# A change to a kernel

A Trainium2 kernel in raw Bass. Each change is traced through the code before it is run; then its result is given, and at the end why.

## The inputs

From the reference program:

~~~python
kernel_name = 'mk_seq_postln_d1_jaxref_r8_2f11e6'
_drawn_inputs = setup_inputs
def setup_inputs(seed: int=0):
    np.random.seed(seed)
    _w = jnp.asarray
    def _L0_attn_setup():
        import jax, jax.numpy as jnp
        import numpy as np
        EMBED = 128
        WIN = 128
        NUM_HEADS = 16
        HQ = 16
        HKV = 4
        HEAD_DIM = EMBED // NUM_HEADS
        G = HQ // HKV
        key = jax.random.key(seed)
        k = jax.random.split(key, 5)
        B, S = (1, 256)
        x = jax.random.normal(k[0], (B, S, EMBED), dtype=jnp.float32)
        Wq = jax.random.normal(k[1], (HQ * HEAD_DIM, EMBED), dtype=jnp.float32) * 0.02
        Wk = jax.random.normal(k[2], (HKV * HEAD_DIM, EMBED), dtype=jnp.float32) * 0.02
        Wv = jax.random.normal(k[3], (HKV * HEAD_DIM, EMBED), dtype=jnp.float32) * 0.02
        Wo = jax.random.normal(k[4], (EMBED, HQ * HEAD_DIM), dtype=jnp.float32) * 0.02
        return {'x': x, 'Wq': Wq, 'Wk': Wk, 'Wv': Wv, 'Wo': Wo}
    _L0_attn_in = _L0_attn_setup()
    def _L0_ffn_setup():
        import jax, jax.numpy as jnp
        import numpy as np
        TOP_K = 2
        key = jax.random.key(seed)
        ks = jax.random.split(key, 5)
        B, T, D, E, F = (2, 256, 128, 8, 256)
        scale_d = 1.0 / np.sqrt(D)
        scale_f = 1.0 / np.sqrt(F)
        return {'x': jax.random.normal(ks[0], (B, T, D), jnp.float32), 'kernel_router_DE': jax.random.normal(ks[1], (D, E), jnp.float32) * scale_d, 'kernel_gating_EDF': jax.random.normal(ks[2], (E, D, F), jnp.float32) * scale_d, 'kernel_up_EDF': jax.random.normal(ks[3], (E, D, F), jnp.float32) * scale_d, 'kernel_down_EFD': jax.random.normal(ks[4], (E, F, D), jnp.float32) * scale_f}
    _L0_ffn_in = _L0_ffn_setup()
    _d = {'L0_attn_x': _L0_attn_in['x'], 'L0_attn_Wq': _L0_attn_in['Wq'], 'L0_attn_Wk': _L0_attn_in['Wk'], 'L0_attn_Wv': _L0_attn_in['Wv'], 'L0_attn_Wo': _L0_attn_in['Wo'], 'L0_ffn_kernel_router_DE': _L0_ffn_in['kernel_router_DE'], 'L0_ffn_kernel_gating_EDF': _L0_ffn_in['kernel_gating_EDF'], 'L0_ffn_kernel_up_EDF': _L0_ffn_in['kernel_up_EDF'], 'L0_ffn_kernel_down_EFD': _L0_ffn_in['kernel_down_EFD']}
    _x0 = _d['L0_attn_x']
    _d['L0_attn_x'] = jax.random.normal(jax.random.fold_in(jax.random.key(seed), 1), (2, 2048, 128), dtype=_x0.dtype)
    del _x0
    return _d
def setup_inputs(seed=0):
    import zlib
    import numpy as np
    out = dict(_drawn_inputs(seed))
    spreads = {}
    factors = {'L0_attn_Wq': 8.0, 'L0_attn_Wk': 8.0, 'L0_attn_Wv': 2.886}
    for name, (base, spread) in spreads.items():
        noise = np.random.default_rng([zlib.crc32(name.encode()), seed]).standard_normal(out[name].shape)
        drawn = base * np.exp(spread * noise) if base else spread * noise
        out[name] = jnp.asarray(drawn.astype(out[name].dtype))
    for name, factor in factors.items():
        out[name] = (out[name] * factor).astype(out[name].dtype)
    return out
~~~

## The kernel

This version passes the check below. Parts that the changes do not touch are left out, as marked.

~~~python
from contextlib import ExitStack
import numpy as np
import concourse.bass as bass
from concourse import mybir
F32 = mybir.dt.float32
F32R = mybir.dt.float32r
BF16 = mybir.dt.bfloat16
I32 = mybir.dt.int32
ALU = mybir.AluOpType
ACT = mybir.ActivationFunctionType
AX = mybir.AxisListType
P = 128
D = 128
SEQ = 2048
NB = 2
TOK = NB * SEQ
NT = TOK // P
TPS = SEQ // P
KV, G, HD = 4, 4, 8
NR, NV = 2, 2
GT = 4 * P
NGR = TOK // GT
TC = G * P
E, F = 8, 256
FH = F // P
NH = E * FH
SCALE = 1.0 / float(np.sqrt(np.float32(HD)))
BIG = 1e30
EPS = 1e-5
RSQRT_SEED = 0x5F3759DF
KA, KB = 48, 50
RING = 8
RT_OPS = 23
RT_TILES = 8
LN2_OPS = 23
C_ID = 0
C_REV = C_ID + P
C_ADD = C_REV + E
C_DREP = C_ADD + 32
C_SEL = C_DREP + 32
C_VSEL = C_SEL + 2
C_BLK = C_VSEL + 2
C_ROW = C_BLK + 16
C_LO = C_ROW + 2
C_F32_END = C_LO + 2
C_ONEQ = C_F32_END
C_AL = C_ONEQ + P
C_AR = C_AL + 32
C_ONEK = C_AR + 32
C_BL = C_ONEK + P
C_BR = C_BL + 64
C_END = C_BR + 64
M_ONEQ, M_AL, M_AR, M_ONEK, M_BL, M_BR, M_END = (c - C_ONEQ for c in (C_ONEQ, C_AL, C_AR, C_ONEK, C_BL, C_BR, C_END))
FIRST = -2
def first_of_batch(t):
    return t % TPS == 0
def last_of_batch(t):
    return t % TPS == TPS - 1
def a_items(t):
    return [0, 1, 2, 3] + ([] if last_of_batch(t) else [4])
def b_items(t):
    return [i for i in range(5) if not (i == 0 and first_of_batch(t)) and not (i == 3 and last_of_batch(t))]
ITEMS = []
for s_ in range(FIRST, NT):
# ... lines 65 to 68 left out
AT = {it: n for n, it in enumerate(ITEMS)}
COUNT = {}
# ... lines 71 to 73 left out
N_A = sum(it[0] == "A" for it in ITEMS)
N_B = len(ITEMS) - N_A
def b_done(t):
    return COUNT["B", t, b_items(t)[-1]]
def rounds(t):
    full = [i for i in b_items(t) if i < 4]
    halves = ([] if first_of_batch(t) else [(4, 0)]) + ([] if last_of_batch(t) else [(4, 1)])
    pieces = [(i, None) for i in full] + halves
    if len(full) == 3:
        pieces = [(full[0], None), (full[1], None), (full[2], None), halves[0]]
    return [pieces[n:n + 2] for n in range(0, len(pieces), 2)]
ROUND_AT = {}
for t_ in range(NT):
    for n_ in range(len(rounds(t_))):
        ROUND_AT[t_, n_] = len(ROUND_AT) + 1
ITEM_ROUND = {}
for t_ in range(NT):
    for n_, pieces_ in enumerate(rounds(t_)):
        for i_, half_ in pieces_:
            ITEM_ROUND[t_, i_] = max(ITEM_ROUND.get((t_, i_), 0), ROUND_AT[t_, n_])
B_LIST = [it for it in ITEMS if it[0] == "B"]
def ln_group(s):
    m = (s - 5) // 4
    return m if (s - 5) % 4 == 0 and 0 <= m < NGR else None
def x_tile(s):
    t = s - 6
    return t if 0 <= t < NT else None
def lg_group(s):
    m = (s - 10) // 4
    return m if (s - 10) % 4 == 0 and 0 <= m < NGR else None
def rt_batch(s):
    m = (s - 15) // 8
    return m if (s - 15) % 8 in (0, 1) and 0 <= m < NT // RT_TILES else None
def projected(s):
    for n in range(1, NGR):
        for what, at in (("q", max(4 * n - 7, FIRST)), ("k", 4 * n - 5), ("v", 4 * n - 4)):
            if s == at:
                return n, what
    return None
TAIL_END = NT + 9
SMALL, STEP_OF = {}, {}
for s_ in range(FIRST, TAIL_END):
    if 0 <= s_ + 1 < NT:
        SMALL["nm", s_ + 1] = len(SMALL) + 1
    if x_tile(s_) is not None:
        SMALL["x1T", x_tile(s_)] = len(SMALL) + 1
    if projected(s_) is not None:
        SMALL[projected(s_)[::-1]] = len(SMALL) + 1
    if lg_group(s_) is not None:
        SMALL["lg", lg_group(s_)] = len(SMALL) + 1
    for key_ in SMALL:
        STEP_OF.setdefault(key_, s_)
def k_ready(n):
    return 5 * n + 4
def attention_moe(nc, x, xT, wq, wk, wv, wo, wr, wg, wu, wd, consts, out, q_scr):
    with ExitStack() as ctx:
        def sb(name, shape, dt=F32):
            return ctx.enter_context(nc.sbuf_tensor(name, shape, dt))
        def sem(name):
            return ctx.enter_context(nc.semaphore(name))
        cst = sb("cst", [P, C_F32_END])
        mraw = sb("mraw", [P, M_END])
        ident = cst[:, C_ID:C_ID + P]
# ... lines 137 to 141 left out
        wo_sb = sb("wo_sb", [P, D])
# ... lines 143 to 151 left out
        kt = sb("kt", [P, GT])
        q = sb("q", [P, 2, 4, TC], F32R)
        kx = sb("kx", [P, SEQ // 32, NV, 32], F32R)
        vx = sb("vx", [P, SEQ // 64, NR, 32])
        probs = sb("probs", [P, RING, NR, GT])
        mp = sb("mp", [P, 2, 2, NR, 4, NV])
        nmz = sb("nmz", [P, 2, P], F32R)
        stage = sb("stage", [4 * KV, 2, P], F32R)
        po = sb("po", [P, GT])
        rden = sb("rden", [P, P])
        attT = sb("attT", [P, P])
        st6 = sb("st6", [P, 4, 6])
        mv = sb("mv", [P, 2, 4, 2])
        nw = sb("nw", [P, 2, 3, 4])
        x1T = sb("x1T", [P, TOK])
        lgs = sb("lgs", [P, NT, E])
        rt = sb("rt", [P, 8, RT_TILES, E])
        rs = sb("rs", [P, 11, RT_TILES])
        wt = sb("wt", [P, NT, E])
        xh = sb("xh", [P, 2, GT], F32R)
# ... lines 172 to 180 left out
        pX = [ctx.enter_context(nc.psum_tensor(f"pX{i}", [P, 2, 512], F32)) for i in range(3)]
        pV = ctx.enter_context(nc.psum_tensor("pV", [P, 512], F32))
        pM = ctx.enter_context(nc.psum_tensor("pM", [P, 512], F32))
# ... lines 184 to 189 left out
        s_z = sem("s_z")
# ... lines 191 to 196 left out
        m_psum = sem("m_psum")
        m_evac = sem("m_evac")
# ... lines 199 to 212 left out
        oT_done = sem("oT_done")
        nd_psum = sem("nd_psum")
        den_done = sem("den_done")
        att_done = sem("att_done")
        y_psum = sem("y_psum")
        z_done = sem("z_done")
        st_done = sem("st_done")
        mv_done = sem("mv_done")
        ln_seed = sem("ln_seed")
        ln_ops = sem("ln_ops")
        x1_done = sem("x1_done")
# ... lines 224 to 234 left out
        s_out = sem("s_out")
        def wait(eng, s, n):
            if n > 0:
                eng.wait_ge(s, n)
        def pair(item):
            return pX[AT[item] % 3]
        def wait_pair(eng, item):
            n = AT[item] - 3
            if n >= 0:
                old = ITEMS[n]
                eng.wait_ge(a_max if old[0] == "A" else exp_done, COUNT[old])
        def tile(t):
            return z[:, t, :]
        NORMS = 12
        MOE_STEPS = {max(2 * i - 1, 0): NT + i for i in range(TAIL_END - NT)}
        block = ctx.enter_context(nc.Block())
        @block.sync
        def _(sp):
            xg = xT.rearrange("d (n t) -> d n t", t=2 * GT)
            sp.dma_start(xt[:, 0, :], xg[:, 0, :]).then_inc(xt_in, 16)
            sp.dma_start(wq_sb[:], wq).then_inc(s_wq, 16)
            sp.dma_start(wk_sb[:], wk).then_inc(s_wk, 16)
            sp.dma_start(cst[:], consts[:, 0:C_F32_END]).then_inc(s_cst, 16)
            sp.dma_start(wv_sb[:], wv).then_inc(s_wv, 16)
            sp.wait_ge(xt_in, 16)
            sp.dma_start(xt[:, 1, :], xg[:, 1, :]).then_inc(xt_in, 16)
            def queries_out(n):
                scr = q_scr[n % 2]
                wait(sp, q_in, 96 * n)
                for j, src in enumerate((qh, ql)):
                    sp.wait_ge(q_split, 2 * n + j + 1)
                    for g in range(G):
                        sp.dma_start(scr[j].rearrange("a p c g t -> (a p) c g t")[:, :, g, :],
                                     src[32 * g:32 * g + 32, :].bitcast(F32).rearrange("p (c t) -> p c t", t=32)
                                     ).then_inc(q_out, 16)
            def queries_in(n):
                scr = q_scr[n % 2]
                sp.wait_ge(q_out, 128 * (n + 1))
                if n >= 2:
                    sp.wait_ge(b_psum, b_done(4 * (n - 2) + 3))
                for j, part in enumerate((0, 1, 0)):
                    for pr in range(NR):
                        row = 64 * pr + 16 * j
                        sp.dma_start(q[row:row + 16, n % 2].bitcast(F32).rearrange("p s c -> p (s c)"),
                                     scr[part, pr].rearrange("p c g t -> p (c g t)")).then_inc(q_in, 16)
            def step(s):
                if 0 <= s + 1 < NT:
                    a = s + 1
                    sp.wait_ge(m_evac, SMALL["nm", a])
                    wait(sp, nm_in, 64 * a)
                    for v in range(KV):
                        row = 64 * (v // 2) + KA + v % 2
                        sp.dma_start(
                            q[row:row + 1, (a // 4) % 2, a % 4, :].bitcast(F32).rearrange("o (c t) -> o c t", c=4),
                            stage[4 * v:4 * v + 4, a % 2, :].bitcast(F32)).then_inc(nm_in, 16)
                for n in range(1, NGR):
                    if s == max(4 * n - 6, FIRST):
                        queries_out(n)
                    if s == (-1 if n == 1 else 4 * n - 4):
                        queries_in(n)
                    if s == 4 * n - 4 and n + 1 < NGR:
                        sp.wait_ge(m_evac, SMALL["v", n])
                        sp.wait_ge(xt_in, 16 * (n + 1))
                        sp.dma_start(xt[:, (n + 1) % 2, :], xg[:, n + 1, :]).then_inc(xt_in, 16)
                if s == FIRST:
                    sp.dma_start(wo_sb[:], wo).then_inc(s_wts, 16)
                    sp.dma_start(wr_sb[:], wr).then_inc(s_wts, 16)
                    sp.dma_start(z[:], x.rearrange("(t p) d -> p t d", p=P)).then_inc(s_z, 16)
                    sp.dma_start(wd_sb[:], wd).then_inc(s_wd, 16)
                if 2 <= s < 10 and s % 2 == 0:
                    c = (s - 2) // 2
                    wait(sp, s_split, 2 * c)
                    sp.dma_start(raw[:], (wg, wu)[c // 2][:, (c % 2) * 1024:(c % 2 + 1) * 1024]).then_inc(s_raw, 16)
            queries_out(0)
# ... lines 309 to 312 left out
            for b in range(NGR):
                sp.wait_ge(ln2_ops, b * LN2_OPS + LN2_OPS)
                sp.dma_start(out.rearrange("(t p) d -> p t d", p=P)[:, b * 4:b * 4 + 4, :],
                             z[:, b * 4:b * 4 + 4, :]).then_inc(s_out, 16)
            sp.wait_ge(s_out, 16 * NGR)
        @block.gpsimd
        def _(pool):
            pool.memset(nmz[:].bitcast(F32), 0.0).then_inc(s_zero, 1)
            pool.memset(vx[:], 0.0).then_inc(s_zero, 1)
            def spread_keys(n, v):
                c0 = (16 * n) % (SEQ // 32)
                return pool.tensor_scalar(kx[:, c0:c0 + 16, v, :], kh[:].bitcast(F32).rearrange("p (c k) -> p c k", k=32),
                                          cst[:, C_ROW + v:C_ROW + v + 1], cst[:, C_SEL + v:C_SEL + v + 1],
                                          ALU.mult, ALU.add)
            def spread_values(n):
                if n >= 4:
                    t = min(4 * (n - 4) + 4, TPS - 1)
                    pool.wait_ge(pv_done, ROUND_AT[t, len(rounds(t)) - 1])
                c0 = (8 * n) % (SEQ // 64)
                pool.tensor_tensor(
                    vx[:, c0:c0 + 8, :, 0:16], vs[:].rearrange("p c (a e) -> p c a e", a=NR),
                    cst[:, C_BLK:C_BLK + 16].rearrange("p (c a e) -> p c a e", c=1, a=1).broadcast_to([P, 8, NR, 16]),
                    ALU.mult).then_inc(v_done, 1)
            def project(n, what):
                if what == "k":
                    done = k_ready(n - 1)
                    pool.wait_ge(m_evac, SMALL["k", n])
                    pool.wait_ge(k_ops, done)
                    pool.tensor_copy(kh[:], ks[:]).then_inc(k_ops, 1)
                    pool.wait_ge(k_ops, done + 1)
                    pool.tensor_scalar(kt[:], kh[:].bitcast(F32), cst[:, C_LO:C_LO + 1], None, ALU.mult).then_inc(k_ops, 1)
                    pool.wait_ge(k_ops, done + 2)
                    pool.tensor_tensor(kh[:], ks[:], kt[:], ALU.subtract).then_inc(k_ops, 1)
                    pool.wait_ge(k_ops, done + 3)
                    if n >= 4:
                        pool.wait_ge(b_psum, b_done(min(4 * (n - 4) + 4, TPS - 1)))
                    for v in range(NV):
                        spread_keys(n, v).then_inc(k_ops, 1)
                if what == "q":
                    pool.wait_ge(m_evac, SMALL["q", n])
                    pool.wait_ge(q_out, 128 * n)
                    pool.tensor_copy(qh[:], qs[:]).then_inc(q_split, 1)
                    pool.wait_ge(q_split, 2 * n + 1)
                    pool.tensor_tensor(ql[:], qs[:], qh[:].bitcast(F32), ALU.subtract).then_inc(q_split, 1)
                if what == "v":
                    pool.wait_ge(m_evac, SMALL["v", n])
                    spread_values(n)
# ... lines 360 to 382 left out
            def split_weights(c):
                hi, lo = ((gh, gl), (uh, ul))[c // 2]
                cols = slice((c % 2) * 1024, (c % 2 + 1) * 1024)
                pool.wait_ge(s_raw, 16 * c + 16)
                pool.tensor_copy(hi[:, cols], raw[:]).then_inc(s_split, 1)
                pool.wait_ge(s_split, 2 * c + 1)
                pool.tensor_tensor(lo[:, cols], raw[:], hi[:, cols].bitcast(F32), ALU.subtract).then_inc(s_split, 1)
            def split_tokens(b):
                pool.wait_ge(m_evac, SMALL["x1T", 4 * b + 3])
                if b >= 2:
                    pool.wait_ge(u_psum, (b - 1) * NH)
                cols = x1T[:, b * GT:(b + 1) * GT]
                pool.tensor_copy(xh[:, b % 2, :], cols).then_inc(xh_done, 1)
                pool.wait_ge(xh_done, b + 1)
                pool.tensor_tensor(xl[:, b % 2, :], cols, xh[:, b % 2, :].bitcast(F32),
                                   ALU.subtract).then_inc(xl_done, 1)
            def step(s):
                if projected(s) is not None:
                    project(*projected(s))
                if ln_group(s) is not None:
                    norm(ln_group(s))
                if 3 <= s < 11 and s % 2 == 1:
                    split_weights((s - 3) // 2)
                if s in (20, 21):
                    split_tokens(s - 20)
# ... lines 408 to 412 left out
        def _(pe):
            def q_cols(t, rows, pr, a, b):
                return q[64 * pr:64 * pr + rows, (t // 4) % 2, t % 4, a * P:b * P]
            def k_cols(rows, pr, a, b):
                return kx[64 * pr:64 * pr + rows, a:b].rearrange("p c v k -> p (c v k)")
            def mask_rows(pr, a, b):
                return mask[64 * pr:64 * pr + 64, a:b]
            def scores_a(t, i):
# ... lines 421 to 439 left out
                else:
# ... lines 441 to 445 left out
                    for pr in range(NR):
                        mm = pe.matmul(bank[:, pr, 0:256].rearrange("p (a k) -> p a k", k=32),
                                       mask_rows(pr, M_ONEQ, M_ONEQ + P),
                                       mask_rows(pr, M_AR, M_AR + 32).rearrange("p (o k) -> p o k", o=1).broadcast_to([64, 8, 32]),
                                       start=False, stop=True, skip_group_check=True)
                mm.then_inc(a_psum, 1)
            def scores_b(t, i):
                item = ("B", t, i)
# ... lines 454 to 457 left out
                wait_pair(pe, item)
                def triangle(pr, a, b, cols):
                    return pe.matmul(bank[:, pr, a * P:b * P].rearrange("p (c g t) -> p c g t", g=G, t=32),
                                     mask_rows(pr, M_ONEK, M_ONEK + P),
                                     mask_rows(pr, cols, cols + 32 * (b - a)).rearrange(
                                         "p (c o t) -> p c o t", o=1, t=32).broadcast_to([64, b - a, G, 32]),
                                     start=False, stop=True, skip_group_check=True)
# ... lines 465 to 475 left out
                else:
# ... lines 477 to 482 left out
                    for pr in range(NR):
                        mm = triangle(pr, 0 if left else 2, 4 if right else 2, M_BL if left else M_BR)
                mm.then_inc(b_psum, 1)
            def values(t, n):
                first = [True, True]
                if n == 0:
                    wait(pe, att_done, t)
                    need = t if last_of_batch(t) else t + 1
                    pe.wait_ge(v_done, need // 4 + 1)
                pieces = rounds(t)[n]
                pe.wait_ge(exp_done, max(COUNT["B", t, i] for i, half in pieces))
                c = 2 * (t % TPS)
                for part, (i, half) in enumerate(pieces):
                    if half is None:
                        chunk, cols = c + i - 1, slice(0, TC)
                    else:
                        chunk, cols = (c - 2, c + 3)[half], slice(256 * half, 256 * half + 256)
                    src = probs[:, (COUNT["B", t, i] - 1) % RING]
                    for pr in range(NR):
                        row = 32 * (2 * part + pr)
                        mm = pe.matmul(pV[row:row + 32, cols], vx[:, chunk, pr, :], src[:, pr, cols],
                                       start=n == 0, stop=True, skip_group_check=True)
                mm.then_inc(pv_done, 1)
            def maxima(a):
                pe.wait_ge(nm_done, a + 1)
                return pe.matmul(pM[:, 0:P], nmz[:, a % 2, :], identr[:], start=True, stop=True,
                                 skip_group_check=True)
            def sums(t):
                pe.wait_ge(oT_done, t + 1)
                for at, cols in ((0, C_ADD), (P, C_DREP)):
                    for g in range(G):
                        mm = pe.matmul(pV[32 * g:32 * g + 32, at:at + P], cst[:, cols:cols + 32],
                                       po[:].rearrange("p (c g t) -> p c g t", c=4, g=G)[:, :, g, :], start=at == 0, stop=True, skip_group_check=True)
                mm.then_inc(nd_psum, 1)
            def output(t):
                pe.wait_ge(att_done, t + 1)
                pe.matmul(pM[:, 256:384], attT[:], wo_sb[:], start=True, stop=True,
                          skip_group_check=True).then_inc(y_psum, 1)
            def turn(t):
                pe.wait_ge(x1_done, t + 1)
                return pe.transpose(pM[:, P:2 * P], tile(t), ident)
            def logits(m):
                pe.wait_ge(m_evac, SMALL["x1T", 4 * m + 3])
                for t in range(4 * m, 4 * m + 4):
                    mm = pe.matmul(pM[:, (t % 4) * E:(t % 4 + 1) * E], x1T[:, t * P:(t + 1) * P], wr_sb[:],
                                   start=t % 4 == 0, stop=True, skip_group_check=True)
                mm.then_inc(m_psum, 1)
            def tokens(n):
                return xt[:, n % 2, :].rearrange("p (c o k) -> p c o k", o=2, k=32)[:, :, 0, :]
            def values_of(bank, n):
                for c in range(8):
                    mm = pe.matmul(bank[:, c * 32:(c + 1) * 32], xt[:, n % 2, c * P:(c + 1) * P], wv_sb[:],
                                   start=c == 0, stop=True, skip_group_check=True)
                return mm
            def project(n, what):
                pe.wait_ge(xt_in, 16 * (n + 1))
                if what == "k":
                    mm = pe.matmul(pM[:], wk_sb[:], tokens(n), start=True, stop=True, skip_group_check=True)
                elif what == "q":
                    mm = pe.matmul(pM[:], wq_sb[:], tokens(n), start=True, stop=True, skip_group_check=True)
                else:
                    mm = values_of(pM, n)
                mm.then_inc(m_psum, 1)
            def a_item(t, i):
                if 0 <= t < NT and i in a_items(t):
                    scores_a(t, i)
            def b_item(t, i):
                if 0 <= t < NT and i in b_items(t):
                    scores_b(t, i)
            def has(t):
                return 0 <= t < NT
            def step(s):
                if s == FIRST:
                    pe.wait_ge(s_const, 4)
                if s == 1:
                    pe.wait_ge(s_wts, 32)
                a_item(s + 2, 0)
                b_item(s, 0)
                if has(s - 1):
                    for n in range(1, len(rounds(s - 1))):
                        values(s - 1, n)
                if has(s + 1) or x_tile(s) is not None:
                    wait(pe, z_done, min(s - 1, NT))
                    at = SMALL["nm", s + 1] if has(s + 1) else SMALL["x1T", x_tile(s)]
                    wait(pe, m_evac, at - 1)
                if has(s + 1):
                    mm = maxima(s + 1)
                if x_tile(s) is not None:
                    mm = turn(x_tile(s))
                if has(s + 1) or x_tile(s) is not None:
                    mm.then_inc(m_psum, int(has(s + 1)) + int(x_tile(s) is not None))
                a_item(s + 2, 1)
                b_item(s, 1)
                a_item(s + 2, 2)
                if has(s - 1):
                    sums(s - 1)
                if projected(s) is not None:
                    wait(pe, m_evac, SMALL[projected(s)[::-1]] - 1)
                    project(*projected(s))
                if lg_group(s) is not None:
                    pe.wait_ge(m_evac, SMALL["lg", lg_group(s)] - 1)
                    logits(lg_group(s))
                b_item(s, 2)
                a_item(s + 2, 3)
                b_item(s, 3)
                if has(s - 1):
                    wait(pe, m_evac, max((SMALL[key] for key in SMALL if STEP_OF[key] <= s), default=0))
                    output(s - 1)
                if has(s):
                    values(s, 0)
                a_item(s + 2, 4)
                b_item(s, 4)
            pe.wait_ge(xt_in, 16)
            pe.wait_ge(s_wq, 16)
            pe.matmul(pX[0][:, 0, :], wq_sb[:], tokens(0), start=True, stop=True, skip_group_check=True).then_inc(p0_psum, 1)
            pe.wait_ge(s_wk, 16)
            pe.matmul(pX[0][:, 1, :], wk_sb[:], tokens(0), start=True, stop=True, skip_group_check=True).then_inc(p0_psum, 1)
            pe.wait_ge(s_wv, 16)
            values_of(pX[1][:, 0, :], 0).then_inc(p0_psum, 1)
            pe.wait_ge(k_ops, k_ready(0))
# ... lines 603 to 610 left out
            def gate_up(b, n):
                cols = slice(n * P, (n + 1) * P)
                def product(bank, hi, lo):
                    pe.matmul(bank, hi[:, cols], xh[:, b % 2, :], start=True, stop=False)
                    pe.matmul(bank, hi[:, cols], xl[:, b % 2, :], start=False, stop=False)
                    return pe.matmul(bank, lo[:, cols], xh[:, b % 2, :], start=False, stop=True)
                wait(pe, sg_done, b * NH + n - 1)
                wait(pe, h_done, b * NH + n - 1)
                product(pX[0][:, n % 2, :], gh, gl).then_inc(g_psum, 1)
                product(pX[1][:, n % 2, :], uh, ul).then_inc(u_psum, 1)
            def down(b, e):
                bank = pX[2][:, e % 2, :]
                wait(pe, h_done, b * NH + FH * e + FH)
                wait(pe, acc_done, b * E + e - 1)
                for t in range(4):
                    for f in range(FH):
                        n = FH * e + f
                        mm = pe.matmul(bank[:, t * P:(t + 1) * P], hid[:, n % 4, t * P:(t + 1) * P],
                                       wd_sb[:, n, :], start=f == 0, stop=f == FH - 1, skip_group_check=True)
                mm.then_inc(d_psum, 1)
            for b in range(NGR):
                pe.wait_ge(xl_done, b + 1)
# ... lines 633 to 642 left out
        def _(act):
# ... lines 644 to 651 left out
            act.activation(kx[:, 0:16, 0, :], kh[:].bitcast(F32).rearrange("p (c k) -> p c k", k=32), ACT.Identity,
                           bias=cst[:, C_SEL:C_SEL + 1], scale=cst[:, C_ROW:C_ROW + 1]).then_inc(k_ops, 1)
            act.copy(identr[:], ident).then_inc(s_const, 1)
            act.wait_ge(s_zero, 2)
            for v in range(NV):
                act.activation(vx[:, :, :, 16 + v], ident[:, 0:64].rearrange("p (c r) -> p c r", r=NR), ACT.Identity,
                               bias=cst[:, C_VSEL + v:C_VSEL + v + 1], scale=0.0).then_inc(s_const, 1)
            act.wait_ge(s_mask, 16)
            act.copy(mask[:], mraw[:]).then_inc(s_const, 1)
            def project(n, what):
                act.wait_ge(m_psum, SMALL[what, n])
                if what == "k":
                    act.wait_ge(k_ops, k_ready(n - 1))
                    act.activation(ks[:], pM[:], ACT.Copy).then_inc(m_evac, 1)
                elif what == "q":
                    act.wait_ge(q_split, 2 * n)
                    act.activation(qs[:], pM[:], ACT.Copy, scale=SCALE).then_inc(m_evac, 1)
                else:
                    act.wait_ge(v_done, n)
                    act.activation(vs[:].rearrange("p c e -> p (c e)"), pM[:, 0:256], ACT.Copy).then_inc(m_evac, 1)
            def exps(t, i):
                if not (0 <= t < NT and i in b_items(t)):
                    return
                item = ("B", t, i)
                n = COUNT[item]
                act.wait_ge(b_psum, n)
                if n > RING:
                    old = B_LIST[n - 1 - RING]
                    act.wait_ge(pv_done, ITEM_ROUND[old[1], old[2]])
                dst = probs[:, (n - 1) % RING]
                src = pair(item)
                if i == 4 and (first_of_batch(t) or last_of_batch(t)):
                    cols = slice(256, 512) if first_of_batch(t) else slice(0, 256)
                    act.activation(dst[:, :, cols], src[:, :, cols], ACT.Exp).then_inc(exp_done, 1)
                else:
                    act.activation(dst, src[:], ACT.Exp).then_inc(exp_done, 1)
            def step(s):
                exps(s, 0)
                if 0 <= s - 1 < NT:
                    act.wait_ge(pv_done, ROUND_AT[s - 1, len(rounds(s - 1)) - 1])
                    wait(act, nd_psum, s - 1)
                    act.copy(po[:], pV[:]).then_inc(oT_done, 1)
                if 0 <= s + 1 < NT:
                    a = s + 1
                    act.wait_ge(m_psum, SMALL["x1T", x_tile(s)] if x_tile(s) is not None else SMALL["nm", a])
                    wait(act, nm_in, 64 * (a - 1))
                    act.activation(stage[:, a % 2, :], pM[0:4 * KV, 0:P], ACT.Copy).then_inc(m_evac, 1)
                t = x_tile(s)
                if t is not None:
                    act.wait_ge(m_psum, SMALL["x1T", t])
                    act.copy(x1T[:, t * P:(t + 1) * P], pM[:, P:2 * P]).then_inc(m_evac, 1)
                exps(s, 1)
                if projected(s) is not None:
                    project(*projected(s))
                m = lg_group(s)
                if m is not None:
                    act.wait_ge(m_psum, SMALL["lg", m])
                    act.copy(lgs[:, 4 * m:4 * m + 4, :], pM[:, 0:4 * E].rearrange("p (t e) -> p t e", e=E)).then_inc(m_evac, 1)
                exps(s, 2)
                exps(s, 3)
                if rt_batch(s) is not None:
                    m = rt_batch(s)
                    if (s - 15) % 8 == 0:
                        act.wait_ge(rt_ops, m * RT_OPS + 2)
                        act.activation(rt[:, 1], rt[:, 0], ACT.Exp).then_inc(rt_exp, 1)
                    else:
                        act.wait_ge(rt_ops, m * RT_OPS + 17)
                        act.activation(rs[:, 7, :], rs[:, 6, :], ACT.Exp).then_inc(rt_exp, 1)
                exps(s, 4)
            for s in range(FIRST, NT):
                step(s)
            act.wait_ge(pv_done, ROUND_AT[NT - 1, 0])
            for b in range(NGR):
                for n in range(NH):
                    if b == 0 and n in MOE_STEPS:
                        step(MOE_STEPS[n])
                    if b == 0 and n == 0:
                        act.wait_ge(pv_done, len(ROUND_AT))
                    act.wait_ge(g_psum, b * NH + n + 1)
                    wait(act, h_done, b * NH + n - 1)
                    act.activation(sg[:, n % 2, :], pX[0][:, n % 2, :], ACT.Silu).then_inc(sg_done, 1)
        @block.vector
        def _(dve):
# ... lines 735 to 748 left out
            def each(v):
                return v.rearrange("p (t o) -> p t o", o=1).broadcast_to([P, RT_TILES, E])
            def rt_op(m, n):
                lg = lgs[:, m * RT_TILES:(m + 1) * RT_TILES, :]
                ls, ex, pr, eq, key, one1, one2, p2 = (rt[:, i] for i in range(8))
                mx, sm, ri, m1, km, m2, dm, e2, den, w1, w2 = (rs[:, i, :] for i in range(11))
                rev = cst[:, C_REV:C_REV + E].rearrange("p (o e) -> p o e", o=1).broadcast_to([P, RT_TILES, E])
                if n == 0:
                    dve.wait_ge(m_evac, SMALL["lg", 2 * m + 1])
                if n == 2:
                    dve.wait_ge(rt_exp, m * 2 + 1)
                if n == 17:
                    dve.wait_ge(rt_exp, m * 2 + 2)
                wait(dve, rt_ops, m * RT_OPS + n)
                def largest(dst, src):
                    return dve.tensor_reduce(dst, src, AX.X, ALU.max)
# ... lines 765 to 811 left out
            def largest_score(t, i):
                if not (0 <= t < NT and i in a_items(t)):
                    return
                item = ("A", t, i)
                src = pair(item)
                dve.wait_ge(a_psum, COUNT[item])
                if i == 0:
                    wait(dve, nm_done, t - 1)
                if i < 4:
                    c = 4 * (t % TPS)
                    n = (min(c + i + 4, SEQ // 32) - max(c + i - 4, 0)) * 32
                    dve.tensor_reduce(mp[:, t % 2, 0, :, i, :],
                                      src[:, :, 0:2 * n].rearrange("p r (c v k) -> p r v c k", v=NV, k=32),
                                      AX.XY, ALU.max).then_inc(a_max, 1)
                else:
                    dve.tensor_reduce(mp[:, t % 2, 1].rearrange("p r c v -> p r (c v)"),
                                      src[:, :, 0:256].rearrange("p r (a k) -> p r a k", k=32),
                                      AX.X, ALU.max).then_inc(a_max, 1)
            def negated(t):
                parts = 1 if last_of_batch(t) else 2
                dve.wait_ge(a_max, COUNT["A", t, a_items(t)[-1]])
                if t >= 2:
                    dve.wait_ge(m_psum, SMALL["nm", t - 2])
                dve.tensor_reduce(nmz[:, t % 2, 0:4 * KV].rearrange("p (r v c) -> p r c v", r=NR, v=NV),
                                  mp[:, t % 2, 0:parts].rearrange("p n r c v -> p r c v n"),
                                  AX.X, ALU.max, negate=True).then_inc(nm_done, 1)
            def step(s):
                t, a = s - 1, s + 2
                m, half = rt_batch(s), (s - 15) % 8
                largest_score(a, 0)
                if 0 <= t - 1 < NT:
                    dve.wait_ge(st_done, t)
                    dve.bn_aggr(mv[:, ((t - 1) // 4) % 2, (t - 1) % 4, :], st6[:, (t - 1) % 4, :]).then_inc(mv_done, 1)
                largest_score(a, 1)
                g = ln_group(s)
                if g is not None:
                    y = nw[:, g % 2, 1, :]
                    dve.wait_ge(mv_done, 4 * g + 4)
                    if g >= 2:
                        dve.wait_ge(x1_done, 4 * (g - 1))
                    dve.tensor_scalar(nw[:, g % 2, 0, :], mv[:, g % 2, :, 1], EPS, None, ALU.add).then_inc(ln_seed, 1)
                    dve.wait_ge(ln_seed, 2 * g + 1)
                    dve.tensor_scalar(y.bitcast(I32), nw[:, g % 2, 0, :].bitcast(I32), -0.5, float(RSQRT_SEED),
                                      ALU.mult, ALU.add).then_inc(ln_seed, 1)
                if m is not None and half == 0:
                    for n in range(0, 2):
                        rt_op(m, n)
                largest_score(a, 2)
                if 0 <= t < NT:
                    dve.wait_ge(nd_psum, t + 1)
                    wait(dve, att_done, t)
                    dve.reciprocal(rden[:], pV[:, P:2 * P]).then_inc(den_done, 1)
                    dve.wait_ge(den_done, t + 1)
                    wait(dve, y_psum, t)
                    dve.tensor_tensor(attT[:], pV[:, 0:P], rden[:], ALU.mult).then_inc(att_done, 1)
                if m is not None and half == 1:
                    for n in range(17, RT_OPS):
                        rt_op(m, n)
                largest_score(a, 3)
                largest_score(a, 4)
                if 0 <= a < NT:
                    negated(a)
                if 0 <= t < NT:
                    if t == 0:
                        dve.wait_ge(s_z, 16)
                    dve.wait_ge(y_psum, t + 1)
                    dve.tensor_tensor(tile(t), pM[:, 256:384], tile(t), ALU.add).then_inc(z_done, 1)
                if m is not None and half == 0:
                    for n in range(2, 9):
                        rt_op(m, n)
                if 0 <= t < NT:
                    if t >= 4:
                        dve.wait_ge(mv_done, t - 3)
                    dve.wait_ge(z_done, t + 1)
                    dve.bn_stats(st6[:, t % 4, :], tile(t)).then_inc(st_done, 1)
                if m is not None and half == 0:
                    for n in range(9, 17):
                        rt_op(m, n)
            dve.wait_ge(q_split, 1)
            dve.scalar_tensor_tensor(ql[:], pX[0][:, 0, :], SCALE, qh[:].bitcast(F32), ALU.mult,
                                     ALU.subtract).then_inc(q_split, 1)
            dve.wait_ge(k_ops, 1)
            dve.wait_ge(s_cst, 16)
            dve.scalar_tensor_tensor(kh[:], kh[:].bitcast(F32), cst[:, C_LO + 1:C_LO + 2], pX[0][:, 1, :], ALU.mult,
                                     ALU.add).then_inc(k_ops, 1)
            for s in range(FIRST, NT):
                step(s)
            def hidden(b, n):
                dve.wait_ge(sg_done, b * NH + n + 1)
                dve.wait_ge(u_psum, b * NH + n + 1)
                wait(dve, d_psum, b * E + (n - 4) // 2 + 1)
                dve.tensor_tensor(hid[:, n % 4, :], sg[:, n % 2, :], pX[1][:, n % 2, :], ALU.mult).then_inc(h_done, 1)
            def accumulate(b, e):
                bank = pX[2][:, e % 2, :]
                dve.wait_ge(d_psum, b * E + e + 1)
                wait(dve, acc_done, b * E + e)
                if e == 0 and b % 2 == 0:
                    dve.wait_ge(rt_ops, (b // 2 + 1) * RT_OPS)
                for t in range(4):
                    op = dve.scalar_tensor_tensor(tile(b * 4 + t), bank[:, t * P:(t + 1) * P],
                                                  wt[:, b * 4 + t, e:e + 1], tile(b * 4 + t), ALU.mult, ALU.add)
                op.then_inc(acc_done, 1)
            def ln2_op(b, n):
                if n >= 8:
                    wait(dve, ln2_ops, b * LN2_OPS + n)
                if n < 4:
                    dve.bn_stats(st6[:, n, :], tile(b * 4 + n)).then_inc(ln2_ops, 1)
                elif n < 8:
                    dve.bn_aggr(mv[:, 0, n - 4, :], st6[:, n - 4, :]).then_inc(ln2_ops, 1)
                elif n < 19:
                    rsqrt_op(n - 8, mv[:, 0, :, 1])
                else:
                    i = n - 19
                    dve.tensor_scalar(tile(b * 4 + i), tile(b * 4 + i), mv[:, 0, i, 0:1], nw[:, 0, 1, i:i + 1],
                                      ALU.subtract, ALU.mult).then_inc(ln2_ops, 1)
            for b in range(NGR):
                for n in range(NH):
# ... lines 929 to 947 left out
            for n in range(LN2_OPS):
                if n == 0:
                    dve.wait_ge(acc_done, NGR * E)
                if n == 4:
                    dve.wait_ge(ln2_ops, (NGR - 1) * LN2_OPS + 4)
                ln2_op(NGR - 1, n)
def constants():
    cst = np.zeros((P, C_END), np.float32)
    cst[:, C_ID:C_ID + P] = np.eye(P)
    cst[:, C_REV:C_REV + E] = np.arange(E, 0, -1)
    for part in range(2):
        for pr in range(NR):
            base = 32 * (2 * part + pr)
            for v in range(NV):
                for e in range(HD):
                    cst[base + HD * v + e, C_ADD + (2 * pr + v) * HD + e] = 1.0
                    cst[base + 16 + v, C_DREP + (2 * pr + v) * HD + e] = 1.0
    for pr in range(NR):
        for v in range(NV):
            cst[64 * pr + KA + v, C_SEL + v] = 1.0
    for v in range(NV):
        cst[:, C_VSEL + v] = np.arange(P) // 32 % 2 == v
        cst[:, C_BLK + HD * v:C_BLK + HD * v + HD] = cst[:, C_VSEL + v:C_VSEL + v + 1]
    row = np.arange(P) % 64
    for v in range(NV):
        cst[:, C_ROW + v] = (row < KA) & (row // HD % 2 == v)
# ... lines 974 to 976 left out
    for pr in range(NR):
# ... lines 978 to 985 left out
def kernel(L0_attn_x, L0_attn_Wq, L0_attn_Wk, L0_attn_Wv, L0_attn_Wo, L0_ffn_kernel_router_DE,
# ... lines 987 to 1011 left out
    ins = [nc.dram_tensor(n, a.shape, mybir.dt.from_np(a.dtype), kind="ExternalInput").ap() for n, a in arrays.items()]
    out = nc.dram_tensor("out", (TOK, D), F32, kind="ExternalOutput").ap()
    q_scr = nc.dram_tensor("q_scr", (2, 2, NR, 16, GT // 32, G, 32), F32, kind="Internal").ap()
# ... lines 1015 to 1018 left out
~~~

## The check

Each version is built for the chip and then run in the instruction-level simulator with its race detector on. The run must end, and the outputs must be finite and agree with the reference within bounds. A version can fail by a data race, a semaphore race, a deadlock, NaN or inf, wrong values, a read of memory that it has not written, or a refusal by the build. The simulator fills memory that was never written with NaN and refuses most reads of bytes that still belong to an earlier tile. The race detector takes semaphore waits and drains, with what follows from them, as order. Queue order serves between TensorE's matmuls and transposes, except in the row-tile case below; on another engine it does not order a compute instruction's write after an earlier compute instruction's read, whatever the distance. It also counts as data races, when nothing orders them, two engines on one PSUM bank and 32-partition quadrant, reads included; two matmuls from different row tiles of one tiling mode into one bank and quadrant; and two Pool instructions in which different Q7 cores both read or both write the same 16 partitions, the cores being counted from each operand's start partition. A wait on an engine's compute instruction covers its earlier compute instructions. Most reads of SBUF or PSUM bytes last written under another tensor's name are refused, padding included.

## Change 1, to the kernel above

~~~diff
--- before.py
+++ after.py
@@ -36,8 +36,8 @@
 C_ID = 0
 C_REV = C_ID + P
 C_ADD = C_REV + E
-C_DREP = C_ADD + 32
-C_SEL = C_DREP + 32
+C_DEN = C_ADD + 32
+C_SEL = C_DEN + KV
 C_VSEL = C_SEL + 2
 C_BLK = C_VSEL + 2
 C_ROW = C_BLK + 16
@@ -93,24 +93,24 @@
             ITEM_ROUND[t_, i_] = max(ITEM_ROUND.get((t_, i_), 0), ROUND_AT[t_, n_])
 B_LIST = [it for it in ITEMS if it[0] == "B"]
 def ln_group(s):
-    m = (s - 5) // 4
-    return m if (s - 5) % 4 == 0 and 0 <= m < NGR else None
+    m = (s - 6) // 4
+    return m if (s - 6) % 4 == 0 and 0 <= m < NGR else None
 def x_tile(s):
-    t = s - 6
+    t = s - 7
     return t if 0 <= t < NT else None
 def lg_group(s):
-    m = (s - 10) // 4
-    return m if (s - 10) % 4 == 0 and 0 <= m < NGR else None
+    m = (s - 11) // 4
+    return m if (s - 11) % 4 == 0 and 0 <= m < NGR else None
 def rt_batch(s):
-    m = (s - 15) // 8
-    return m if (s - 15) % 8 in (0, 1) and 0 <= m < NT // RT_TILES else None
+    m = (s - 16) // 8
+    return m if (s - 16) % 8 in (0, 1) and 0 <= m < NT // RT_TILES else None
 def projected(s):
     for n in range(1, NGR):
         for what, at in (("q", max(4 * n - 7, FIRST)), ("k", 4 * n - 5), ("v", 4 * n - 4)):
             if s == at:
                 return n, what
     return None
-TAIL_END = NT + 9
+TAIL_END = NT + 10
 SMALL, STEP_OF = {}, {}
 for s_ in range(FIRST, TAIL_END):
     if 0 <= s_ + 1 < NT:
@@ -121,6 +121,8 @@
         SMALL[projected(s_)[::-1]] = len(SMALL) + 1
     if lg_group(s_) is not None:
         SMALL["lg", lg_group(s_)] = len(SMALL) + 1
+    if 0 <= s_ - 1 < NT:
+        SMALL["att", s_ - 1] = len(SMALL) + 1
     for key_ in SMALL:
         STEP_OF.setdefault(key_, s_)
 def k_ready(n):
@@ -158,8 +160,9 @@
         nmz = sb("nmz", [P, 2, P], F32R)
         stage = sb("stage", [4 * KV, 2, P], F32R)
         po = sb("po", [P, GT])
-        rden = sb("rden", [P, P])
-        attT = sb("attT", [P, P])
+        rden = sb("rden", [P, G * KV])
+        att = sb("att", [P, P])
+        attT = sb("attT", [P, 2, P])
         st6 = sb("st6", [P, 4, 6])
         mv = sb("mv", [P, 2, 4, 2])
         nw = sb("nw", [P, 2, 3, 4])
@@ -509,15 +512,16 @@
                                  skip_group_check=True)
             def sums(t):
                 pe.wait_ge(oT_done, t + 1)
-                for at, cols in ((0, C_ADD), (P, C_DREP)):
-                    for g in range(G):
-                        mm = pe.matmul(pV[32 * g:32 * g + 32, at:at + P], cst[:, cols:cols + 32],
-                                       po[:].rearrange("p (c g t) -> p c g t", c=4, g=G)[:, :, g, :], start=at == 0, stop=True, skip_group_check=True)
+                for g in range(G):
+                    mm = pe.matmul(pV[:, 36 * g:36 * g + 36], po[:, g * P:(g + 1) * P], cst[:, C_ADD:C_ADD + 36],
+                                   start=g == 0, stop=True, skip_group_check=True)
                 mm.then_inc(nd_psum, 1)
+            def turn_heads(t):
+                pe.wait_ge(att_done, t + 1)
+                pe.transpose(pM[:, 384:512], att[:], ident).then_inc(m_psum, 1)
             def output(t):
-                pe.wait_ge(att_done, t + 1)
-                pe.matmul(pM[:, 256:384], attT[:], wo_sb[:], start=True, stop=True,
-                          skip_group_check=True).then_inc(y_psum, 1)
+                return pe.matmul(pM[:, 256:384], attT[:, t % 2, :], wo_sb[:], start=True, stop=True,
+                                 skip_group_check=True)
             def turn(t):
                 pe.wait_ge(x1_done, t + 1)
                 return pe.transpose(pM[:, P:2 * P], tile(t), ident)
@@ -561,10 +565,11 @@
                 if has(s - 1):
                     for n in range(1, len(rounds(s - 1))):
                         values(s - 1, n)
-                if has(s + 1) or x_tile(s) is not None:
-                    wait(pe, z_done, min(s - 1, NT))
-                    at = SMALL["nm", s + 1] if has(s + 1) else SMALL["x1T", x_tile(s)]
-                    wait(pe, m_evac, at - 1)
+                if has(s + 1) or has(s - 2) or x_tile(s) is not None:
+                    wait(pe, m_evac, max((SMALL[key] for key in SMALL if STEP_OF[key] < s), default=0))
+                if has(s - 2):
+                    wait(pe, z_done, s - 2)
+                    output(s - 2).then_inc(y_psum, 1)
                 if has(s + 1):
                     mm = maxima(s + 1)
                 if x_tile(s) is not None:
@@ -577,20 +582,23 @@
                 if has(s - 1):
                     sums(s - 1)
                 if projected(s) is not None:
+                    wait(pe, z_done, s - 1)
                     wait(pe, m_evac, SMALL[projected(s)[::-1]] - 1)
                     project(*projected(s))
                 if lg_group(s) is not None:
+                    pe.wait_ge(z_done, min(s - 1, NT))
                     pe.wait_ge(m_evac, SMALL["lg", lg_group(s)] - 1)
                     logits(lg_group(s))
                 b_item(s, 2)
                 a_item(s + 2, 3)
                 b_item(s, 3)
+                a_item(s + 2, 4)
                 if has(s - 1):
-                    wait(pe, m_evac, max((SMALL[key] for key in SMALL if STEP_OF[key] <= s), default=0))
-                    output(s - 1)
+                    wait(pe, z_done, s - 1)
+                    wait(pe, m_evac, SMALL["att", s - 1] - 1)
+                    turn_heads(s - 1)
                 if has(s):
                     values(s, 0)
-                a_item(s + 2, 4)
                 b_item(s, 4)
             pe.wait_ge(xt_in, 16)
             pe.wait_ge(s_wq, 16)
@@ -690,7 +698,8 @@
                 if 0 <= s - 1 < NT:
                     act.wait_ge(pv_done, ROUND_AT[s - 1, len(rounds(s - 1)) - 1])
                     wait(act, nd_psum, s - 1)
-                    act.copy(po[:], pV[:]).then_inc(oT_done, 1)
+                    act.copy(po[:].rearrange("p (g c t) -> p c g t", g=G, c=4),
+                             pV[:].rearrange("p (c g t) -> p c g t", g=G, c=4)).then_inc(oT_done, 1)
                 if 0 <= s + 1 < NT:
                     a = s + 1
                     act.wait_ge(m_psum, SMALL["x1T", x_tile(s)] if x_tile(s) is not None else SMALL["nm", a])
@@ -711,12 +720,16 @@
                 exps(s, 3)
                 if rt_batch(s) is not None:
                     m = rt_batch(s)
-                    if (s - 15) % 8 == 0:
+                    if (s - 16) % 8 == 0:
                         act.wait_ge(rt_ops, m * RT_OPS + 2)
                         act.activation(rt[:, 1], rt[:, 0], ACT.Exp).then_inc(rt_exp, 1)
                     else:
                         act.wait_ge(rt_ops, m * RT_OPS + 17)
                         act.activation(rs[:, 7, :], rs[:, 6, :], ACT.Exp).then_inc(rt_exp, 1)
+                if 0 <= s - 1 < NT:
+                    act.wait_ge(m_psum, SMALL["att", s - 1])
+                    wait(act, y_psum, s - 2)
+                    act.copy(attT[:, (s - 1) % 2, :], pM[:, 384:512]).then_inc(m_evac, 1)
                 exps(s, 4)
             for s in range(FIRST, NT):
                 step(s)
@@ -835,14 +848,28 @@
                 dve.tensor_reduce(nmz[:, t % 2, 0:4 * KV].rearrange("p (r v c) -> p r c v", r=NR, v=NV),
                                   mp[:, t % 2, 0:parts].rearrange("p n r c v -> p r c v n"),
                                   AX.X, ALU.max, negate=True).then_inc(nm_done, 1)
+            def residual(t):
+                if 0 <= t < NT:
+                    if t == 0:
+                        dve.wait_ge(s_z, 16)
+                    dve.wait_ge(y_psum, t + 1)
+                    read = max((SMALL[key] for key in (("nm", t + 3), ("x1T", t - 5)) if key in SMALL), default=0)
+                    wait(dve, m_evac, read)
+                    dve.tensor_tensor(tile(t), pM[:, 256:384], tile(t), ALU.add).then_inc(z_done, 1)
+                    if t >= 4:
+                        dve.wait_ge(mv_done, t - 3)
+                    dve.wait_ge(z_done, t + 1)
+                    dve.bn_stats(st6[:, t % 4, :], tile(t)).then_inc(st_done, 1)
+            def aggregate(t):
+                if 0 <= t < NT:
+                    dve.wait_ge(st_done, t + 1)
+                    dve.bn_aggr(mv[:, (t // 4) % 2, t % 4, :], st6[:, t % 4, :]).then_inc(mv_done, 1)
             def step(s):
                 t, a = s - 1, s + 2
-                m, half = rt_batch(s), (s - 15) % 8
+                m, half = rt_batch(s), (s - 16) % 8
                 largest_score(a, 0)
-                if 0 <= t - 1 < NT:
-                    dve.wait_ge(st_done, t)
-                    dve.bn_aggr(mv[:, ((t - 1) // 4) % 2, (t - 1) % 4, :], st6[:, (t - 1) % 4, :]).then_inc(mv_done, 1)
                 largest_score(a, 1)
+                residual(t - 1)
                 g = ln_group(s)
                 if g is not None:
                     y = nw[:, g % 2, 1, :]
@@ -857,13 +884,18 @@
                     for n in range(0, 2):
                         rt_op(m, n)
                 largest_score(a, 2)
+                aggregate(t - 1)
                 if 0 <= t < NT:
                     dve.wait_ge(nd_psum, t + 1)
                     wait(dve, att_done, t)
-                    dve.reciprocal(rden[:], pV[:, P:2 * P]).then_inc(den_done, 1)
+                    nd = pV[:, 0:4 * 36].rearrange("p (g e) -> p g e", g=G)
+                    dve.reciprocal(rden[:].rearrange("p (g v) -> p g v", g=G), nd[:, :, 32:36]).then_inc(den_done, 1)
                     dve.wait_ge(den_done, t + 1)
-                    wait(dve, y_psum, t)
-                    dve.tensor_tensor(attT[:], pV[:, 0:P], rden[:], ALU.mult).then_inc(att_done, 1)
+                    wait(dve, m_psum, SMALL["att", t - 1] if t else 0)
+                    dve.tensor_tensor(att[:].rearrange("p (g v e) -> p g v e", g=G, v=KV),
+                                      nd[:, :, 0:32].rearrange("p g (v e) -> p g v e", v=KV),
+                                      rden[:].rearrange("p (g v o) -> p g v o", g=G, v=KV).broadcast_to([P, G, KV, HD]),
+                                      ALU.mult).then_inc(att_done, 1)
                 if m is not None and half == 1:
                     for n in range(17, RT_OPS):
                         rt_op(m, n)
@@ -871,21 +903,8 @@
                 largest_score(a, 4)
                 if 0 <= a < NT:
                     negated(a)
-                if 0 <= t < NT:
-                    if t == 0:
-                        dve.wait_ge(s_z, 16)
-                    dve.wait_ge(y_psum, t + 1)
-                    dve.tensor_tensor(tile(t), pM[:, 256:384], tile(t), ALU.add).then_inc(z_done, 1)
                 if m is not None and half == 0:
-                    for n in range(2, 9):
-                        rt_op(m, n)
-                if 0 <= t < NT:
-                    if t >= 4:
-                        dve.wait_ge(mv_done, t - 3)
-                    dve.wait_ge(z_done, t + 1)
-                    dve.bn_stats(st6[:, t % 4, :], tile(t)).then_inc(st_done, 1)
-                if m is not None and half == 0:
-                    for n in range(9, 17):
+                    for n in range(2, 17):
                         rt_op(m, n)
             dve.wait_ge(q_split, 1)
             dve.scalar_tensor_tensor(ql[:], pX[0][:, 0, :], SCALE, qh[:].bitcast(F32), ALU.mult,
@@ -961,7 +980,7 @@
             for v in range(NV):
                 for e in range(HD):
                     cst[base + HD * v + e, C_ADD + (2 * pr + v) * HD + e] = 1.0
-                    cst[base + 16 + v, C_DREP + (2 * pr + v) * HD + e] = 1.0
+                cst[base + 16 + v, C_DEN + 2 * pr + v] = 1.0
     for pr in range(NR):
         for v in range(NV):
             cst[64 * pr + KA + v, C_SEL + v] = 1.0
~~~

### Trace

**1. The diff, in order.**
- Constants: `C_DREP` (32 columns) becomes `C_DEN` (4 columns), adjacent to `C_ADD`.
- `ln_group`, `x_tile`, `lg_group` and `rt_batch` each start one step later. `TAIL_END` goes from `NT + 9` to `NT + 10`.
- `SMALL` gains `"att"`, last in each step.
- `rden` shrinks to [P,16]; `att` is new; `attT` gets two slots.
- PE `sums` writes tokens on partitions into pV, four groups of 36 columns. `turn_heads` writes pM columns 384:512. `output` loses its wait and runs one step later.
- PE `step`: new pM waits, `output(s-2)` before maxima, `z_done` waits at projections and logits, `a_item(s+2,4)` earlier.
- ACT: `po` is stored (g c t); a copy pM -> `attT` is added; the rt offset is 16.
- DVE: `residual` runs one step later, `aggregate` later within its step; normalisation uses a broadcast `rden`; rt ops 2..16 are joined.
- `constants`: one denominator column per (pr, v).

**2. Does `sums` compute the same attention?** `po[:, g*P:(g+1)*P]` is 128 tokens in (c t) order for group g. The right operand is 32+4 columns. Out column (2pr+v)*8+e gathers row base+8v+e, and column 32+2pr+v gathers row base+16+v. `att` column is 32g+8v'+e, the same feature order as the old `attT` rows, so `wo_sb` still matches. In pV, `start=g == 0` clears the bits of all four quadrants; g=1..3 use disjoint columns with clear bits and overwrite. 144 columns fit the bank. The values agree.

**3. Operands of the normalisation.** The reciprocal reads `nd[:, :, 32:36]`, [P,4,4], into 16 columns. The multiply has one PSUM tensor input and one SBUF input with three free dimensions, and writes fp32. The Trainium skill (PSUM page) allows one PSUM tensor input on VectorE. `wait_ge(den_done, t + 1)` orders `rden` after its write. `values(t,0)` waits `att_done >= t`, so pV is not rewritten under DVE.

**4. The order of m_psum and m_evac.** Step s numbers nm, x1T, projection, lg, att. PE issues maxima/turn, projection, logits, `turn_heads`; ACT evacuates in the same order. At s=1: nm 2, then k for n=1 (4-5=-1) and v (0) are already past, then att 0. The counts follow program order on both engines.

**5. att and attT reuse.** DVE writes `att` for t after `m_psum >= SMALL["att", t-1]`, when the earlier transpose is complete. ACT writes `attT[(s-1)%2]` after `y_psum >= s-2`, so `output(s-3)`, which read the same slot, is done. `output(s-2)` waits for all `m_evac` with `STEP_OF[key] < s`, which includes att s-2. Closed.

**6. pM among three engines, middle step s=12.** PE waits for evacuations of steps below 12 and `z_done >= 10`, then writes output(10), maxima(13), turn(5). ACT waits `m_psum` for x1T 5, then reads. DVE `residual(10)` waits `y_psum >= 11` and `m_evac` at max(nm 13, x1T 5), so it reads after ACT. `turn_heads(11)` waits `z_done >= 11`, after residual(10). No conflict in this step.

**7. pM in the tail.** At s=33 (NT=32), residual(31) reads pM. At s=34 `has(s - 2)` is false, so the `z_done` wait is skipped, while `turn(27)` writes pM after `x1_done >= 28` and step-33 evacuations. Those waits cover norm(6) and x1T 26, not residual(31). Is there another order? A `down(0, 0)` placed before step 34 would wait `h_done >= 2`, which could cover it, but the PE loop's interleaving there is left out. This is a possible PSUM conflict, not settled by the printed lines.

**8. LayerNorm statistics.** At s=6, tiles up to s-3=3 are aggregated, giving `mv_done` 4 before the `4*g+4` wait. Reuse of an `mv` slot at tile 8 follows residual(8), which waits for x1T 3 and so for x1_done 4, after norm(0). Closed.

**9. Are all steps up to `TAIL_END` run?** The main loops cover s up to 31. The tail goes through `MOE_STEPS = {max(2 * i - 1, 0): NT + i for i in range(TAIL_END - NT)}`. Before the change i ran 0..8, keys 0,1,3,5,7,9,11,13,15, steps 32..40. Now i runs 0..9 and adds key 17 for step 41. ACT's loop is `for n in range(NH)` with `if b == 0 and n in MOE_STEPS`. NH = E*FH = 8*2 = 16, so n ends at 15. Step 41 is never run on ACT.

**10. Is step 41 needed?** `rt_batch(41)`: (41-16)//8 = 3, remainder 25%8 = 1, and 3 < 32/8 = 4. It is the second half of batch 3. The old offset 15 put this half at step 40, key 15, the last reachable one. Step 40 now holds only half 0, ops 0..16.

**11. What waits on it?** In step 41 ACT would issue the exponential of `rs[:, 6, :]`, the eighth `rt_exp` increment. Batches 0..2 give 6 and batch 3 half 0 gives 7. Even if the left-out DVE lines reach step 41, `rt_op(3, 17)` waits `rt_exp >= 3*2+2 = 8` and never passes. If they follow `MOE_STEPS` as ACT does, ops 17..22 are never issued and `rt_ops` stops at 3*23+17 = 86.

**12. The blocked consumer.** `accumulate(b, 0)` with b=6 runs `dve.wait_ge(rt_ops, (6 // 2 + 1) * RT_OPS)`, which is 92. The count cannot pass 86 in either case. b=4 needs only 69 and passes. DVE stops by b=6, `acc_done` and `ln2_ops` stop, and SP's `wait_ge(ln2_ops, ...)` for the last blocks and the final `s_out` wait are never met.

**13. Weighing.** The lost step 41 follows wholly from printed lines and blocks every schedule. The step-34 overlap on pM would be met earlier, but hangs on left-out ordering. The forecast is a hang at the routing wait for token groups 6 and 7, with a PSUM conflict as the lesser alternative.

Verdict before the run: it deadlocks (chance of passing: 3 in 100).

### Result

The version failed with a data race.

~~~text
PsumBankConflict: PSUM bank conflict (core 0): PE WRITE(pM) and the earlier DVE READ(pM) both use PSUM bank 7, partitions 0-31, and nothing orders them: the earlier instruction is DVE instruction #428 and engine PE is only synchronized with DVE instructions through #427.
Prior Instruction I-7876 : DVE TensorTensor wait:S[m_evac]>=118 out=[dt.float32@z_set+3968:[[4096, 128], [1, 128]]] in=[dt.float32@pM_set+256:[[512, 128], [1, 128]], dt.float32@z_set+3968:[[4096, 128], [1, 128]]] op=AluOpType.add  update:S[z_done]++1
Current Instruction I-3850 :  PE Matmult wait:S[x1_done]>=28 out=[dt.float32@pM_set+128:[[512, 128], [1, 128]]] in=[dt.float32@cst_set:[[196, 128], [1, 128]], dt.float32@z_set+3456:[[4096, 128], [1, 128]]] start_tensor_calc=True stop_tensor_calc=True is_transpose=True tile_size=(128, 128) tile_position=(0, 0)  update:S[m_psum]++1
~~~

## Trying a fix

Step 7 found it: DVE #428, z offset 3968, is `residual(31)`; PE's `Matmult` on offset 3456 is `turn(27)`, whose `x1_done` wait of 28 omits it. The repair needs `z_done` at 32 before `turn(27)`. Steps 9 to 12's lost step 41 must also be mended.

~~~diff
--- before.py
+++ after.py
@@ -250,5 +250,5 @@
             return z[:, t, :]
         NORMS = 12
-        MOE_STEPS = {max(2 * i - 1, 0): NT + i for i in range(TAIL_END - NT)}
+        MOE_STEPS = {max(2 * i - 3, i): NT + i for i in range(TAIL_END - NT)}
         block = ctx.enter_context(nc.Block())
         @block.sync
@@ -568,6 +568,6 @@
                 if has(s + 1) or has(s - 2) or x_tile(s) is not None:
                     wait(pe, m_evac, max((SMALL[key] for key in SMALL if STEP_OF[key] < s), default=0))
+                    wait(pe, z_done, min(s - 2, NT))
                 if has(s - 2):
-                    wait(pe, z_done, s - 2)
                     output(s - 2).then_inc(y_psum, 1)
                 if has(s + 1):
~~~

At step 34 the wait becomes `z_done` 32, reached by `residual(31)` in step 33, which needs only `output(31)` and earlier evacuations, so no cycle forms. The keys become 0, 1, 2, 3, 5, 7, 9, 11, 13, 15, so step 41 runs at n=15. The main risk is the left-out tails, above all whether Pool reaches `norm(7)`, now in step 34, and how PE and DVE place their steps. A pass is likelier than not. Chance of passing: 73 in 100.

The patched version passed the check.

The run confirms that the two hunks together pass; the patched version was not run on a chip. The moved wait cures the race and asks for nothing new up to step 33. No run had the `z_done` hunk without the hunk on `MOE_STEPS`, so the hang the latter forestalls is traced, not shown. It gives up some spreading: step 34 comes one `n` earlier and steps 35 to 40 two. The wait could also stand under `x_tile(s)`.

## Why change 1 failed

Before change 1, `wait(pe, z_done, min(s - 1, NT))` stood under the condition shared with `x_tile(s)`; the change left the new wait to steps with `has(s - 2)`.

The deciding rule comes from the check's statement; the Trainium skill's PSUM page agrees. There, a TensorE write overlapping a VectorE read of one bank and quadrant raises `PSUM_COLLISION`, disjoint columns included, and the read mostly returns wrong data. A chip would be harmed whenever the two overlap in time (not run).

The trace in hindsight. Step 7 found the exact pair, then left it open: "A `down(0, 0)` placed before step 34 would wait `h_done >= 2`, which could cover it". Its own finding, that the printed waits left at step 34 do not cover `residual(31)`, was right and should have weighed more. Step 13 ranked this below the hang, although it is met at step 34, long before `b` reaches 6.

The hang of steps 9 to 12 is a separate fault that no run showed. Its arithmetic recounts: key 17 exceeds the last `n`, 15, and 86 is below 92. The patched version lacks it, since `max(2 * i - 3, i)` gives key 15 for i = 9.

Step 4 misses a projection: at s=1, `max(4 * n - 7, FIRST)` with n=2 is 1, so q 2 lies between nm 2 and att 0. The order across the engines still holds.

To carry over. When a wait moves under a narrower condition, list the steps that satisfied only the old one, here the tail steps with `x_tile(s)` alone, and check that a remaining wait covers the last access that another engine made, a read or a write, to the same PSUM bank and quadrant. Rank faults by the step at which each is met.
